# A change to a kernel

A Trainium2 kernel in raw Bass. Each change is traced through the code before it is run; then its result is given, and at the end why.

## The inputs

From the reference program:

~~~python
kernel_name = 'mk_xattn_ffn_d1_seqx_r4_3f722a'
~~~

The reference program's inputs, by name, type and shape:

~~~text
x: float32 [4, 512, 256]
ctx_1024: float32 [4, 512, 256]
L0_xattn_igate_kernel: float32 [768, 8]
L0_xattn_igate_bias: float32 [8]
L0_xattn_fgate_kernel: float32 [768, 8]
L0_xattn_fgate_bias: float32 [8]
L0_ffn_w_router: float32 [256, 32]
L0_ffn_w_gate: float32 [32, 256, 256]
L0_ffn_w_up: float32 [32, 256, 256]
L0_ffn_w_down: float32 [32, 256, 256]
~~~

## The kernel

This version passes the check below. Parts that the changes do not touch are left out, as marked.

~~~python
from contextlib import ExitStack
import concourse.bass as bass
from concourse import mybir
ALU = mybir.AluOpType
ACT = mybir.ActivationFunctionType
F32 = mybir.dt.float32
BF16 = mybir.dt.bfloat16
I32 = mybir.dt.int32
U32 = mybir.dt.uint32
AX_X = mybir.AxisListType.X
P = 128
NEG = -1.0e30
LN_EPS = 1e-5
NORM_EPS = 1e-6
def build(nc, x, ctx_in, ik, ib, fk, fb, w_router, w_gate, w_up, w_down, consts, out):
    B, S, D = x.shape
    NH = ik.shape[1]
    HD = D // NH
    H1 = HD + 1
    CH = S // P
    NT = B * CH
    G = D // P
    HG = P // HD
    E = w_gate.shape[0]
    T = B * S
    C = -(-5 * T // (4 * E))
    SLOTS = E * C
    ROW = D + 4
    CW = 96
    NSLOT = 11
    LAG = 5
    CHOSEN = LAG + CH
    xbuf = nc.dram_tensor("xbuf", [SLOTS, ROW], F32).ap()
    x_t = x.rearrange("b (c p) d -> p (b c) d", p=P)
    ctx_t = ctx_in.rearrange("b (c p) d -> p (b c) d", p=P)
    out_rows = out.rearrange("b s d -> (b s) d")
    out_t = out.rearrange("b (c p) d -> p (b c) d", p=P)
    with ExitStack() as stack:
        def sb(name, shape, dt=F32):
            return stack.enter_context(nc.sbuf_tensor(name, shape, dt))
        def psum(name, shape, dt=F32):
            return stack.enter_context(nc.psum_tensor(name, shape, dt))
        def sem(name):
            return stack.enter_context(nc.semaphore(name))
        W = sb("W", [P, NSLOT, 3, G, D])
        Wflat = W[:].rearrange("p s m g d -> p s (m g d)")
        rowsX = sb("rowsX", [P, NT, ROW])
        ctxN = sb("ctxN", [P, NT, D])
        qkT = sb("qkT", [P, 2 * G, T])
        qT, kT = qkT[:, 0:G, :], qkT[:, G:2 * G, :]
        decay = sb("decay", [P, 4, NH * P])
        xn = sb("xn", [P, 2, D])
        st1 = sb("st1", [P, NT, 6])
        mv1 = sb("mv1", [P, NT, 2])
        ve = sb("ve", [P, 4, NH * H1 + CW - H1])
        vp = sb("vp", [P, 2, NH, H1])
        carried = sb("carried", [P, NH, H1])
        hs = sb("hs", [P, 4, NH, H1])
        sq = sb("sq", [P, 2, NH, HD])
        qm = sb("qm", [P, 2, G, HG, P])
        xt = sb("xt", [P, 2, D])
        xtT = sb("xtT", [P, 2, G, P])
        base = sb("base", [P, 2, D])
        state = sb("state", [P, 2, G, HG * H1])
        fresh = sb("fresh", [P, G * HG * H1])
        tok = sb("tok", [P, CH, P])
        chdec = sb("chdec", [P, B * G, 2])
        small = sb("small", [P, 6, 2, NH])
        st2 = sb("st2", [P, 2, 6])
        bcoef = sb("bcoef", [P, 2, 2, 2])
        gsb = sb("gsb", [P, CH * 2 * B * NH])
        logits = sb("logits", [P, CH, E])
# ... lines 73 to 80 left out
        wr = sb("wr", [P, G, CW])
        bias = sb("bias", [2 * B * NH, 1])
        NC = consts.shape[1]
        cst = sb("cst", [P, NC])
# ... lines 85 to 96 left out
        R = B * NH
        gates_sb, logf, cumf, a_row, m_row, one_row = (
            Wflat[:, NSLOT - 2 + i // 3, (i % 3) * S:(i % 3 + 1) * S] for i in range(6))
        args = sb("args", [P, S])
        m_seq = Wflat[:, NSLOT - 5:NSLOT - 2, :].rearrange("p s n -> p (s n)")[:, 0:CH * NH * P].rearrange(
            "p (h c i) -> p h c i", h=NH, c=CH)
        LATE = 5
        pool_f = qkT[:].rearrange("p a t -> p (a t)")
        NR = 16
        f = [0]
        def cut(n):
            f[0] += n
            return pool_f[:, f[0] - n:f[0]]
# ... lines 110 to 117 left out
        pown = psum("pown", [P, 512])
        pearly = psum("pearly", [P, 512])
        pstate = psum("pstate", [P, 512])
        pmisc = psum("pmisc", [P, 512])
        pgate = pown[:, 0:NT * 2 * NH].rearrange("p (b c g h) -> p c g b h", b=B, c=CH, g=2)
        own = pown[:, 0:NH * H1]
        early = pearly[:, 0:NH * H1]
        def xtT_ps(n):
            return (pmisc if n <= NT - LAG else pq[:, n % 4])[:, 0:G * P]
        def log_ps(n):
            return (pmisc if n <= NT - LAG else pq[:, n % 4])[:, G * P:G * P + CW]
        cnt_ps = pmisc[:, 256 + CW:256 + CW + CH * E]
        x_in = [sem(f"x_in{b}") for b in range(B)]
        c_in = [sem(f"c_in{b}") for b in range(B)]
        cst_in, par_in, par_in2 = sem("cst_in"), sem("par_in"), sem("par_in2")
        w_in = [sem(f"w_in{s}") for s in range(NSLOT)]
        init_set, init_out = sem("init_set"), sem("init_out")
        cstb_set, ones_set = sem("cstb_set"), sem("ones_set")
        ln1_ready, xn_ready, tr1_ready, qk_copied = sem("ln1_ready"), sem("xn_ready"), sem("tr1_ready"), sem("qk_copied")
        rstd1_ready = sem("rstd1_ready")
        gates_done, gates_copied, gatesT_done, gatesT_copied = (
            sem("gates_done"), sem("gates_copied"), sem("gatesT_done"), sem("gatesT_copied"))
        softplus_ready, gate_step, args_ready, exps_ready = (
            sem("softplus_ready"), sem("gate_step"), sem("args_ready"), sem("exps_ready"))
        act_gate = sem("act_gate")
        m_ready, m_in = sem("m_ready"), [sem(f"m_in{b}") for b in range(B)]
        tokT_done, tok_ready, chsel_ready, chdec_done, chdec_ready = (
            sem("tokT_done"), sem("tok_ready"), sem("chsel_ready"), sem("chdec_done"), sem("chdec_ready"))
        mb_raw, mb_ready = sem("mb_raw"), sem("mb_ready")
        ve_ready, vp_ready = sem("ve_ready"), sem("vp_ready")
        scores_done, exp_done, c_ready = sem("scores_done"), sem("exp_done"), sem("c_ready")
        own_done, early_done, state_done, state_ready = (
            sem("own_done"), sem("early_done"), sem("state_done"), sem("state_ready"))
        fresh_ready, carried_ready, hs_ready = sem("fresh_ready"), sem("carried_ready"), sem("hs_ready")
        sq_ready, z_ready, r_ready = sem("sq_ready"), sem("z_ready"), sem("r_ready")
# ... lines 153 to 170 left out
        def chunk(n):
            return slice(n * P, (n + 1) * P)
        def n_state(n):
            return (n // CH) * (CH - 1) + min(n % CH + 1, CH - 1)
        @block.sync
        def _(sp):
            for b in range(B):
                sp.dma_start(rowsX[:, b * CH:(b + 1) * CH, 0:D], x_t[:, b * CH:(b + 1) * CH, :]).then_inc(x_in[b], 16)
                if b == 0:
                    sp.dma_start(cst[:], consts).then_inc(cst_in, 16)
                sp.dma_start(ctxN[:, b * CH:(b + 1) * CH, :], ctx_t[:, b * CH:(b + 1) * CH, :]).then_inc(c_in[b], 16)
                if b == 0:
                    with nc.allow_non_contiguous_dma(reason="small parameters"):
                        for i, kern in enumerate((ik, fk)):
                            sp.dma_start(wg_in[:, :, i, :], kern.rearrange("(a p) h -> p a h", p=P)).then_inc(par_in, 16)
            with nc.allow_non_contiguous_dma(reason="small parameters"):
                sp.wait_ge(zeros_set, 1)
                sp.dma_start(wr[:, :, 0:E], w_router.rearrange("(g p) e -> p g e", p=P)).then_inc(par_in2, 16)
                for i, bb in enumerate((ib, fb)):
                    for r in range(B):
                        lo = (i * B + r) * NH
                        sp.dma_start(bias[lo:lo + NH, :], bb.rearrange("(h a) -> h a", a=1)).then_inc(par_in2, 16)
            sp.wait_ge(init_set, 2)
            k = SLOTS // P
            sp.dma_start(xbuf.rearrange("(p k) r -> p k r", k=k),
                         xinit[:].unsqueeze(1).broadcast_to([P, k, ROW])).then_inc(init_out, 16)
            def load_expert(e):
                s = e % NSLOT
                for m, w in enumerate((w_gate, w_up, w_down)):
                    sp.dma_start(W[:, s, m, :, :], w[e].rearrange("(p g) f -> p g f", g=G)).then_inc(w_in[s], 16)
            for e in range(NSLOT - LATE):
                load_expert(e)
            def store_base(n):
                sp.wait_ge(base_ready, n + 1)
                sp.dma_start(out_t[:, n, :], base[:, n % 2, :]).then_inc(base_out[n % 2], 16)
            def spread_queries(n):
                if n == 0:
                    sp.wait_ge(zeros_set, 2)
                    sp.wait_ge(qk_copied, NT)
                if n >= 2:
                    sp.wait_ge(scores_done, n - 1)
                for h in range(HG):
                    r = slice(h * HD, (h + 1) * HD)
                    sp.dma_start(qm[r, n % 2, :, h, :], qT[r, :, chunk(n)]).then_inc(qm_in[n % 2], 16)
# ... lines 215 to 230 left out
            def load_rows(q):
                sp.dma_start(erow[0:C, 4 * q % NR:4 * q % NR + 4, :],
                             xbuf[4 * q * C:4 * (q + 1) * C, :].rearrange("(e c) r -> c e r", c=C)
                             ).then_inc(erow_in[q % 4], 16)
# ... lines 235 to 237 left out
            for e in range(E):
                if e % 4 == 3 and e // 4 + NR // 4 < E // 4:
                    for i in range(4):
                        sp.wait_ge(e_stored[i], 16 * (e // 4 + 1))
# ... lines 242 to 248 left out
        def _(pool):
            nc.gpsimd.memset(xinit[:], 0.0).then_inc(init_set, 1)
            pool.wait_ge(init_set, 1)
            nc.gpsimd.iota(xinit[:, D + 3:D + 4].bitcast(I32), pattern=[[0, 1]], base=T,
                           channel_multiplier=0).then_inc(init_set, 1)
            nc.gpsimd.iota(rowsX[:, :, D + 3].bitcast(I32), pattern=[[P, NT]], base=0,
                           channel_multiplier=1).then_inc(idset, 1)
            nc.gpsimd.memset(wr[:], 0.0).then_inc(zeros_set, 1)
            nc.gpsimd.memset(ve[:], 1.0).then_inc(ones_set, 1)
            nc.gpsimd.memset(Wflat[0:R, NSLOT - 1, 2 * S:3 * S], 1.0).then_inc(ones_set, 1)
            nc.gpsimd.memset(qm[:], 0.0).then_inc(zeros_set, 1)
            pool.wait_ge(cst_in, 16)
            for b in range(B):
                pool.wait_ge(ln1_ready, b + 1)
                v = mv1[:, b * CH:(b + 1) * CH, 1]
                nc.gpsimd.tensor_tensor(v, v, neghalf[:, 0:CH], ALU.pow).then_inc(rstd1_ready, 1)
            def broadcast_m(n, s):
                b, c = divmod(n, CH)
                pool.wait_ge(m_in[b], 16)
                if n >= 4:
                    pool.wait_ge(own_done, n - 3)
                for signal, count in ((mb_ready, n), (vp_ready, n_state(s) if s >= 0 and n > 1 else 0),
                                      (r_ready, (s - 1) // 2), (rstd_ready, (s - 2) // 2),
                                      (rows_out, 16 * CH * ((s - 3 - LAG) // CH))):
                    if count > 0:
                        pool.wait_ge(signal, count)
                v = decay[:, n % 4, :].rearrange("p (h i) -> p h i", i=P)
                nc.gpsimd.partition_broadcast(v, m_seq[32 * b:32 * b + 1, :, c, :], channels=P).then_inc(mb_raw, 1)
                pool.wait_ge(mb_raw, n + 1)
                nc.gpsimd.affine_select(out=v, in_=v, compare_op=ALU.is_ge, fill=NEG, base=0,
                                        pattern=[[0, NH], [1, P]], channel_multiplier=-1).then_inc(mb_ready, 1)
            def values(n):
                b, c = divmod(n, CH)
                pool.wait_ge(ve_ready, n + 1)
                if n_state(n) > 2:
                    pool.wait_ge(state_done, n_state(n) - 2)
                w = tok[:, c, b * NH:(b + 1) * NH].unsqueeze(2).broadcast_to([P, NH, H1])
                nc.gpsimd.tensor_tensor(vp[:, n_state(n) % 2],
                                        ve[:, n % 4, 0:NH * H1].rearrange("p (h d) -> p h d", h=NH), w,
                                        ALU.mult).then_inc(vp_ready, 1)
            pool.wait_ge(ones_set, 2)
            pool.wait_ge(zeros_set, 2)
            broadcast_m(0, 0)
            broadcast_m(1, 0)
            pool.wait_ge(tok_ready, 1)
            def scatter_rows(b):
                pool.wait_ge(slot_ready, b + 1)
                if b == 0:
                    pool.wait_ge(init_out, 16)
                    pool.wait_ge(idset, 1)
                for n in range(b * CH, (b + 1) * CH):
                    nc.gpsimd.indirect_dma_start(
                        out=xbuf, out_offset=bass.IndirectOffsetOnAxis(ap=slot[:, n:n + 1], axis=0),
                        in_=rowsX[:, n, :], in_offset=None, bounds_check=SLOTS - 1,
                        oob_is_err=False).then_inc(rows_out, 16)
            def head_scale(q):
                pool.wait_ge(z_ready, q + 1)
                nc.gpsimd.tensor_tensor(small[:, 4 + q % 2].rearrange("p c h -> p (c h)"),
                                        small[:, 2 + q % 2].rearrange("p c h -> p (c h)"), neghalf,
                                        ALU.pow).then_inc(r_ready, 1)
            def row_scale(q):
                pool.wait_ge(var_ready, q + 1)
                v = rowsX[:, 2 * q:2 * q + 2, D + 1]
                nc.gpsimd.tensor_tensor(v, v, neghalf[:, 0:2], ALU.pow).then_inc(rstd_ready, 1)
            for s in range(NT):
                if s % CH < CH - 1:
                    values(s)
                if s + 2 < NT:
                    broadcast_m(s + 2, s)
                if s >= CHOSEN + 2 and (s - CHOSEN - 2) % CH == 0:
                    scatter_rows((s - CHOSEN - 2) // CH)
                if s % 2 == 0 and s >= 2:
                    head_scale((s - 2) // 2)
                if s % 2 == 1 and s >= 3:
                    row_scale((s - 3) // 2)
            head_scale(NT // 2 - 1)
            row_scale(NT // 2 - 1)
            scatter_rows(B - 2)
            scatter_rows(B - 1)
            for i in range(2):
                pool.wait_ge(base_out[i], 16 * NT // 2)
            for e in range(E + 2):
                if e < E:
                    pool.wait_ge(e_xt, e + 1)
                    if e >= 4:
                        pool.wait_ge(e_out, e - 3)
                    nc.gpsimd.tensor_tensor(ebase[0:C, e % 4, :], erow[0:C, e % NR, 0:D], ext[0:C, e % 2, :],
                                            ALU.add).then_inc(e_base, 1)
                d = e - 2
                if d >= 0:
                    pool.wait_ge(e_out, d + 1)
                    nc.gpsimd.indirect_dma_start(
                        out=out_rows, out_offset=bass.IndirectOffsetOnAxis(
                            ap=erow[0:C, d % NR, D + 3:D + 4].bitcast(U32), axis=0),
                        in_=eout[0:C, d % 4, :], in_offset=None, bounds_check=T - 1,
                        oob_is_err=False).then_inc(e_stored[d % 4], 16)
        @block.scalar
        def _(act):
            for n in range(NT):
                act.wait_ge(tr1_ready, n + 1)
                nc.scalar.copy(qkT[:, :, chunk(n)],
                               pq[:, n % 4, :].rearrange("p (a t) -> p a t", t=P)).then_inc(qk_copied, 1)
            act.wait_ge(gatesT_copied, 1)
            nc.scalar.activation(logf[0:R, :], gates_sb[R:2 * R, :], ACT.Abs).then_inc(act_gate, 1)
            act.wait_ge(act_gate, 1)
            nc.scalar.activation(logf[0:R, :], logf[0:R, :], ACT.Exp, scale=-1.0).then_inc(act_gate, 1)
            act.wait_ge(act_gate, 2)
            nc.scalar.activation(logf[0:R, :], logf[0:R, :], ACT.Ln, bias=1.0).then_inc(softplus_ready, 1)
            act.wait_ge(args_ready, 1)
            nc.scalar.activation(args[0:3 * R, :], args[0:3 * R, :], ACT.Exp).then_inc(exps_ready, 1)
            act.wait_ge(tokT_done, 1)
            nc.scalar.copy(tok[:], pstate[:].rearrange("p (c r) -> p c r", c=CH)).then_inc(tok_ready, 1)
            act.wait_ge(tok_ready, 1)
            def values(n):
                if n % CH == 0:
                    act.wait_ge(c_in[n // CH], 16)
                if n >= 4:
                    act.wait_ge(own_done, n - 3)
                    act.wait_ge(vp_ready, n_state(n - 4))
                nc.scalar.copy(ve[:, n % 4, 0:NH * H1].rearrange("p (h d) -> p h d", h=NH)[:, :, 0:HD],
                               ctxN[:, n, :].rearrange("p (h d) -> p h d", h=NH)).then_inc(ve_ready, 1)
            act.wait_ge(ones_set, 1)
            def decay_of(n):
                b, c = divmod(n, CH)
                act.wait_ge(mb_ready, n + 1)
                for h in range(NH):
                    v = decay[:, n % 4, h * P:(h + 1) * P]
                    last = nc.scalar.activation(v, v, ACT.Exp,
                                                bias=tok[:, c, 3 * R + b * NH + h:3 * R + b * NH + h + 1])
                last.then_inc(exp_done, 1)
            def squares(q):
                act.wait_ge(hs_ready, 2 * q + 2)
                if q >= 1:
                    act.wait_ge(z_ready, q)
                nc.scalar.activation(sq[:], hs[:, 2 * (q % 2):2 * (q % 2) + 2, :, 0:HD], ACT.Square,
                                     scale=float(HD) ** -0.5).then_inc(sq_ready, 1)
            def copy_x1(n):
                act.wait_ge(xtT_done, n + 1)
                if n >= 2:
                    act.wait_ge(log_done, n - 1)
                nc.scalar.copy(xtT[:, n % 2], xtT_ps(n).rearrange("p (g t) -> p g t", g=G)).then_inc(xtT_ready, 1)
            def base_rows(n):
                act.wait_ge(coef_ready, n // 2 + 1)
                if n >= 2:
                    act.wait_ge(base_out[n % 2], 16 * (n // 2))
                nc.scalar.activation(base[:, n % 2, :], rowsX[:, n, 0:D], ACT.Identity,
                                     bias=bcoef[:, n // 2 % 2, n % 2, 1:2],
                                     scale=bcoef[:, n // 2 % 2, n % 2, 0:1]).then_inc(base_ready, 1)
            def copy_logits(n):
                act.wait_ge(log_done, n + 1)
                if n >= CH and n % CH == 0:
                    act.wait_ge(hot_ready, n // CH)
                nc.scalar.copy(logits[:, n % CH, :], log_ps(n)[:, 0:E]).then_inc(log_ready, 1)
            def exp_logits(b):
                act.wait_ge(lexp_in, b + 1)
                nc.scalar.activation(lwork[:, 1], lwork[:, 0], ACT.Exp).then_inc(lexp_ready, 1)
            values(0)
            values(1)
            decay_of(0)
            for s in range(NT):
                if s + 1 < NT:
                    decay_of(s + 1)
                if s + 2 < NT:
                    values(s + 2)
                if s >= LAG:
                    copy_x1(s - LAG)
                    base_rows(s - LAG)
                if s >= CHOSEN and (s - CHOSEN) % CH == 0:
                    exp_logits((s - CHOSEN) // CH)
                if s % 2 == 0 and s >= 2:
                    squares((s - 2) // 2)
                if s >= LAG:
                    copy_logits(s - LAG)
            n = NT - LAG
            copy_x1(n)
            squares(NT // 2 - 1)
            base_rows(n)
            copy_logits(n)
            copy_x1(n + 1)
            copy_x1(n + 2)
            exp_logits(B - 2)
            copy_logits(n + 1)
            copy_logits(n + 2)
            base_rows(n + 1)
            base_rows(n + 2)
            copy_x1(n + 3)
            copy_x1(n + 4)
            copy_logits(n + 3)
            copy_logits(n + 4)
            exp_logits(B - 1)
            base_rows(n + 3)
            base_rows(n + 4)
            for e in range(E):
                act.wait_ge(e_gu, e + 1)
                if e >= 2:
                    act.wait_ge(e_h, e - 1)
                nc.scalar.activation(esil[:, e % 2],
                                     pq[:, e % 2, 0:G * CW].rearrange("p (g c) -> p g c", g=G)[:, :, 0:C],
                                     ACT.Silu).then_inc(e_sil, 1)
        @block.tensor
        def _(pe):
            def gates(n):
                pe.wait_ge(qk_copied, n + 1)
                for i in range(2 * G):
                    last = nc.tensor.matmul(pown[:, n * 2 * NH:n * 2 * NH + CW], qkT[:, i, chunk(n)], wg[:, i, :],
                                            start=(i == 0), stop=(i == 2 * G - 1))
                last.then_inc(gates_done, 1)
            pe.wait_ge(cst_in, 16)
            for n in range(NT):
                if n % CH == 0:
                    pe.wait_ge(c_in[n // CH], 16)
                pe.wait_ge(xn_ready, n + 1)
                if n >= 4:
                    pe.wait_ge(qk_copied, n - 3)
                for i in range(2 * G):
                    src = xn[:, n % 2, i * P:(i + 1) * P] if i < G else ctxN[:, n, (i - G) * P:(i - G + 1) * P]
                    last = nc.tensor.transpose(pq[:, n % 4, i * P:(i + 1) * P], src, ident)
                last.then_inc(tr1_ready, 1)
                if n == 1:
                    pe.wait_ge(wg_ready, 3)
                if n >= 1:
                    gates(n - 1)
            gates(NT - 1)
            pe.wait_ge(gates_copied, 1)
            for c in range(CH):
                last = nc.tensor.transpose(pearly[0:2 * R, chunk(c)], gsb[:, c * 2 * R:(c + 1) * 2 * R], ident)
            last.then_inc(gatesT_done, 1)
            pe.wait_ge(exps_ready, 1)
            pe.wait_ge(args_ready, 2)
            for c in range(CH):
                last = nc.tensor.transpose(pstate[:, chunk(c)], args[:, chunk(c)], ident)
            last.then_inc(tokT_done, 1)
            pe.wait_ge(chsel_ready, 1)
            nc.tensor.matmul(pmisc[:, 0:2 * B * G], headrow[R:2 * R, :], gsb[R:2 * R, 0:2 * B * G],
                             start=True, stop=True).then_inc(chdec_done, 1)
            def scores(n):
                pe.wait_ge(qm_in[n % 2], 16 * HG * (n // 2 + 1))
                if n >= 2:
                    pe.wait_ge(c_ready, n - 1)
                for g in range(G):
                    last = nc.tensor.matmul(pq[:, 2 * (n % 2) + g, :], kT[:, g, chunk(n)],
                                            qm[:, n % 2, g].rearrange("p h i -> p (h i)"), start=True, stop=True)
                last.then_inc(scores_done, 1)
            def outputs(n):
                c = n % CH
                if c > 0:
                    pe.wait_ge(state_ready, n_state(n - 1))
                    if n_state(n - 1) > 1:
                        pe.wait_ge(carried_ready, n_state(n - 1) - 1)
                    for g in range(G):
                        w = HG * H1
                        last = nc.tensor.matmul(early[:, g * w:(g + 1) * w], qT[:, g, chunk(n)],
                                                state[:, n_state(n - 1) % 2, g, :], start=True, stop=True)
                    last.then_inc(early_done, 1)
                pe.wait_ge(c_ready, n + 1)
                pe.wait_ge(ve_ready, n + 1)
                if n == 0:
                    pe.wait_ge(gates_copied, 1)
                else:
                    pe.wait_ge(hs_ready, n)
                for h in range(NH):
                    last = nc.tensor.matmul(pown[:, h * H1:h * H1 + CW], decay[:, n % 4, h * P:(h + 1) * P],
                                            ve[:, n % 4, h * H1:h * H1 + CW], start=True, stop=True)
                last.then_inc(own_done, 1)
            def state_sum(n):
                k = n_state(n)
                pe.wait_ge(vp_ready, k)
                if k > 1:
                    pe.wait_ge(fresh_ready, k - 1)
                else:
                    pe.wait_ge(tok_ready, 1)
                w = HG * H1
                for g in range(G):
                    last = nc.tensor.matmul(pstate[:, g * w:(g + 1) * w], ctxN[:, n, g * P:(g + 1) * P],
                                            vp[:, k % 2, g * HG:(g + 1) * HG, :].rearrange("p h d -> p (h d)"),
                                            start=True, stop=True)
                last.then_inc(state_done, 1)
            def router(n):
                pe.wait_ge(xtT_ready, n + 1)
                if n == 0:
                    pe.wait_ge(par_in2, 16 * (1 + 2 * B))
                for g in range(G):
                    last = nc.tensor.matmul(log_ps(n), xtT[:, n % 2, g, :], wr[:, g, :], start=(g == 0),
                                            stop=(g == G - 1))
                last.then_inc(log_done, 1)
            def counts(b):
                pe.wait_ge(hot_ready, b + 1)
                for t in range(CH):
                    o_ = cnt_ps[:, t * E:(t + 1) * E]
                    nc.tensor.matmul(o_, ones, hotsum[:], start=True, stop=False)
                    for u in range(t):
                        nc.tensor.matmul(o_, ones, hot[:, b, u, :], start=False, stop=False)
                    last = nc.tensor.matmul(o_, tri, hot[:, b, t, :], start=False, stop=True)
                last.then_inc(cnt_done, 1)
            def transpose_x1(n):
                pe.wait_ge(xt_ready, n + 1)
                if n == 0:
                    pe.wait_ge(chdec_ready, 1)
                for g in range(G):
                    last = nc.tensor.transpose(xtT_ps(n)[:, g * P:(g + 1) * P], xt[:, n % 2, g * P:(g + 1) * P], ident)
                last.then_inc(xtT_done, 1)
            for s in range(NT):
                scores(s)
                if s >= LAG:
                    if s > LAG:
                        pe.wait_ge(log_ready, s - LAG)
                    if s > CHOSEN:
                        pe.wait_ge(cnt_read, (s - CHOSEN - 1) // CH + 1)
                    transpose_x1(s - LAG)
                if s >= 1:
                    outputs(s - 1)
                if s % CH < CH - 1:
                    state_sum(s)
                if s >= CHOSEN and (s - CHOSEN) % CH == 0:
                    pe.wait_ge(xtT_ready, s - LAG + 1)
                    counts((s - CHOSEN) // CH)
                if s >= LAG:
                    router(s - LAG)
            n = NT - LAG
            pe.wait_ge(log_ready, n)
            transpose_x1(n)
            outputs(NT - 1)
            router(n)
            pe.wait_ge(c_ready, NT)
            transpose_x1(n + 1)
            transpose_x1(n + 2)
            pe.wait_ge(log_ready, n + 1)
            counts(B - 2)
            router(n + 1)
            router(n + 2)
            transpose_x1(n + 3)
            transpose_x1(n + 4)
            router(n + 3)
# ... lines 582 to 584 left out
            def e_transpose(e):
                pe.wait_ge(e_xt, e + 1)
                if e >= 2:
                    pe.wait_ge(e_xtT, e - 1)
                bank = (pown, pearly)[e % 2]
                v = ext[0:C, e % 2, :].rearrange("c (p g) -> c g p", g=G)
                for g in range(G):
                    last = nc.tensor.transpose(bank[:, g * C:(g + 1) * C], v[:, g, :], ident[0:C, 0:C])
                last.then_inc(e_xtT_done, 1)
# ... lines 594 to 607 left out
            def e_down(e):
                pe.wait_ge(e_h, e + 1)
                if e >= 2:
                    pe.wait_ge(e_out, e - 1)
                for j in range(G):
                    last = nc.tensor.matmul(pq[0:C, 2 + e % 2, 0:D], ehT[:, e % 2, j, :], W[:, e % NSLOT, 2, j, :],
                                            start=(j == 0), stop=(j == G - 1))
                last.then_inc(e_y, 1)
            e_transpose(0)
            for e in range(E):
                if e + 1 < E:
                    e_transpose(e + 1)
                e_gate_up(e)
                if e >= 1:
                    e_down(e - 1)
            e_down(E - 1)
        @block.vector
        def _(dve):
            V = nc.vector
            V.memset(wg[:], 0.0).then_inc(wg_ready, 1)
            V.memset(hotsum[:], 0.0).then_inc(cstb_set, 1)
            def xn_of(b):
                dve.wait_ge(rstd1_ready, b + 1)
                for n in range(b * CH, (b + 1) * CH):
                    if n >= 2:
                        dve.wait_ge(tr1_ready, n - 1)
                    V.tensor_scalar(xn[:, n % 2, :], rowsX[:, n, 0:D], mv1[:, n, 0:1], mv1[:, n, 1:2],
                                    ALU.subtract, ALU.mult).then_inc(xn_ready, 1)
            for b in range(B):
                dve.wait_ge(x_in[b], 16)
                for n in range(b * CH, (b + 1) * CH):
                    V.bn_stats(st1[:, n, :], rowsX[:, n, 0:D]).then_inc(gate_step, 1)
                for n in range(b * CH, (b + 1) * CH):
                    dve.wait_ge(gate_step, CH * 2 * b + b + n - b * CH + 1)
                    V.bn_aggr(mv1[:, n, :], st1[:, n, :]).then_inc(gate_step, 1)
                dve.wait_ge(gate_step, b * (2 * CH + 1) + 2 * CH)
                v = mv1[:, b * CH:(b + 1) * CH, 1]
                V.tensor_scalar(v, v, LN_EPS, None, ALU.add).then_inc(ln1_ready, 1)
                V.engine_nop().then_inc(gate_step, 1)
                if b >= 1:
                    xn_of(b - 1)
                else:
                    dve.wait_ge(wg_ready, 1)
                    dve.wait_ge(par_in, 16 * 2)
                    wgs = wg[:, :, 0:2 * NH].rearrange("p a (i h) -> p a i h", i=2)
                    V.tensor_copy(wgs[:, 0:G], wg_in[:, 0:G]).then_inc(wg_ready, 1)
                    V.tensor_tensor(wgs[:, G:2 * G], wg_in[:, G:2 * G], wg_in[:, 2 * G:3 * G],
                                    ALU.add).then_inc(wg_ready, 1)
                    dve.wait_ge(cst_in, 16)
                    V.tensor_copy(cstb[:], tri_f).then_inc(cstb_set, 1)
            xn_of(B - 1)
            gs = [B * (2 * CH + 1)]
            def step(ins):
                gs[0] += 1
                ins.then_inc(gate_step, 1)
                dve.wait_ge(gate_step, gs[0])
            dve.wait_ge(gates_done, NT)
            for c in range(CH):
                last = V.tensor_copy(gsb[:, c * 2 * R:(c + 1) * 2 * R].rearrange("p (g b h) -> p g b h", g=2, b=B),
                                     pgate[:, c])
            last.then_inc(gates_copied, 1)
            dve.wait_ge(gatesT_done, 1)
            dve.wait_ge(par_in2, 16 * (1 + 2 * B))
            V.tensor_scalar(gates_sb[0:2 * R, :], pearly[0:2 * R, :], bias[:, 0:1], None,
                            ALU.add).then_inc(gatesT_copied, 1)
            dve.wait_ge(gatesT_copied, 1)
            step(V.tensor_scalar(cumf[0:R, :], gates_sb[R:2 * R, :], 0.0, None, ALU.min))
            dve.wait_ge(softplus_ready, 1)
            step(V.tensor_tensor(logf[0:R, :], cumf[0:R, :], logf[0:R, :], ALU.subtract))
            dve.wait_ge(ones_set, 2)
            step(V.tensor_tensor_scan(cumf[0:R, :], one_row[0:R, :], logf[0:R, :], 0.0, ALU.mult, ALU.add))
            step(V.tensor_tensor(a_row[0:R, :], gates_sb[0:R, :], cumf[0:R, :], ALU.subtract))
            step(V.tensor_tensor_scan(m_row[0:R, :], a_row[0:R, :], a_row[0:R, :], -3.0e38, ALU.max, ALU.max))
            V.tensor_scalar(one_row[0:R, :], m_row[0:R, :], -1.0, None, ALU.mult).then_inc(m_ready, 1)
            mr = m_row[0:R, :].rearrange("p (c i) -> p c i", c=CH)
            ar = a_row[0:R, :].rearrange("p (c i) -> p c i", c=CH)
            ends = mr[:, :, P - 1:P].broadcast_to([R, CH, P])
            A = args[:].rearrange("p (c i) -> p c i", c=CH)
            V.tensor_tensor(A[0:R], ar, ends, ALU.subtract)
            V.memset(A[R:2 * R, 0, :], 0.0)
            V.tensor_tensor(A[R:2 * R, 1:CH, :], mr[:, 0:CH - 1, P - 1:P].broadcast_to([R, CH - 1, P]), mr[:, 1:CH, :],
                            ALU.subtract)
# ... lines 690 to 701 left out
            def decay_scores(n):
                dve.wait_ge(scores_done, n + 1)
                dve.wait_ge(exp_done, n + 1)
                V.scalar_tensor_tensor(out=decay[:, n % 4, :],
                                       in0=pq[:, 2 * (n % 2):2 * (n % 2) + 2, :].rearrange("p g i -> p (g i)"),
                                       scalar=float(HD) ** -0.5, in1=decay[:, n % 4, :],
                                       op0=ALU.mult, op1=ALU.mult).then_inc(c_ready, 1)
            def combine(n):
# ... lines 710 to 713 left out
                if c > 0:
                    w = tok[:, c, R + b * NH:R + (b + 1) * NH].unsqueeze(2).broadcast_to([P, NH, H1])
                    dve.wait_ge(early_done, n_state(n - 1))
                    V.tensor_tensor(carried[:], early.rearrange("p (h d) -> p h d", h=NH), w,
                                    ALU.mult).then_inc(carried_ready, 1)
                    dve.wait_ge(carried_ready, n_state(n - 1))
                    dve.wait_ge(own_done, n + 1)
                    V.tensor_tensor(hs[:, n % 4], ow, carried[:], ALU.add).then_inc(hs_ready, 1)
                else:
                    dve.wait_ge(own_done, n + 1)
                    V.tensor_copy(hs[:, n % 4], ow).then_inc(hs_ready, 1)
# ... lines 725 to 728 left out
                n0 = small[:, 0]
                link(V.scalar_tensor_tensor(out=n0, in0=total, scalar=-1.0, in1=total, op0=ALU.mult, op1=ALU.max))
                link(V.tensor_tensor(n0, n0, tok[:, c:c + 2, 2 * R + b * NH:2 * R + (b + 1) * NH], ALU.max))
                link(V.tensor_scalar(n0, n0, NORM_EPS, None, ALU.add))
                link(V.tensor_tensor(n0, n0, n0, ALU.mult))
                dve.wait_ge(sq_ready, q + 1)
                link(V.tensor_reduce(small[:, 1], sq[:], AX_X, ALU.add))
                if q >= 2:
                    dve.wait_ge(r_ready, q - 1)
                V.scalar_tensor_tensor(out=small[:, 2 + q % 2], in0=n0, scalar=1e-6, in1=small[:, 1],
                                       op0=ALU.mult, op1=ALU.add).then_inc(z_ready, 1)
            links = [0]
            def link(ins):
                links[0] += 1
                ins.then_inc(route_step, 1)
                dve.wait_ge(route_step, links[0])
            def update_state(n):
                k = n_state(n)
                b, c = divmod(n, CH)
                dve.wait_ge(state_done, k)
                if c == 0:
                    if k > 1:
                        dve.wait_ge(early_done, k - 1)
                    V.tensor_tensor(state[:, k % 2].rearrange("p g w -> p (g w)"), pstate[:, 0:G * HG * H1],
                                    blockmask, ALU.mult).then_inc(fresh_ready, 1)
                    dve.wait_ge(fresh_ready, k)
                    V.engine_nop().then_inc(state_ready, 1)
                    return
                V.tensor_tensor(fresh[:], pstate[:, 0:G * HG * H1], blockmask, ALU.mult).then_inc(fresh_ready, 1)
                dve.wait_ge(fresh_ready, k)
                dve.wait_ge(early_done, max(1, k - 2))
                w = HG * H1
                for g in range(G):
                    last = V.scalar_tensor_tensor(out=state[:, k % 2, g, :], in0=state[:, (k - 1) % 2, g, :],
                                                  scalar=chdec[:, b * G + g, c - 1:c], in1=fresh[:, g * w:(g + 1) * w],
                                                  op0=ALU.mult, op1=ALU.add)
                last.then_inc(state_ready, 1)
            def residual(q):
                dve.wait_ge(r_ready, q + 1)
                r = small[:, 4 + q % 2].rearrange("p c h -> p (c h)").unsqueeze(2).broadcast_to([P, 2 * NH, HD])
                hv = hs[:, 2 * (q % 2):2 * (q % 2) + 2].rearrange("p c h d -> p (c h) d")[:, :, 0:HD]
                V.tensor_tensor(hv, hv, r, ALU.mult).then_inc(norm_step, 1)
                dve.wait_ge(norm_step, q + 1)
                xv = rowsX[:, 2 * q:2 * q + 2, 0:D]
                x3 = xv.rearrange("p c (h d) -> p c h d", h=NH)
                link(V.tensor_tensor(x3, x3, hs[:, 2 * (q % 2):2 * (q % 2) + 2, :, 0:HD], ALU.add))
                V.bn_stats(st2[:, 0, :], xv[:, 0])
                link(V.bn_stats(st2[:, 1, :], xv[:, 1]))
                V.bn_aggr(rowsX[:, 2 * q, D:D + 2], st2[:, 0, :])
                link(V.bn_aggr(rowsX[:, 2 * q + 1, D:D + 2], st2[:, 1, :]))
                v = rowsX[:, 2 * q:2 * q + 2, D + 1]
                V.tensor_scalar(v, v, LN_EPS, None, ALU.add).then_inc(var_ready, 1)
            def norm_x1(q):
# ... lines 782 to 784 left out
                for n in (2 * q, 2 * q + 1):
                    V.tensor_scalar(xt[:, n % 2, :], rowsX[:, n, 0:D], rowsX[:, n, D:D + 1],
                                    rowsX[:, n, D + 1:D + 2], ALU.subtract, ALU.mult).then_inc(xt_ready, 1)
                if q >= 2:
                    dve.wait_ge(base_ready, 2 * q - 2)
                mean, rstd = (rowsX[:, 2 * q:2 * q + 2, D + i] for i in range(2))
                V.tensor_scalar(bcoef[:, q % 2, :, 0], rstd, 1.0, None, ALU.add)
                V.scalar_tensor_tensor(out=bcoef[:, q % 2, :, 1], in0=mean, scalar=-1.0, in1=rstd,
                                       op0=ALU.mult, op1=ALU.mult).then_inc(coef_ready, 1)
            def choose(b):
                dve.wait_ge(log_ready, (b + 1) * CH)
                mx, g3, fm = rsm[:, 0, :], rsm[:, 1, :], rsm[:, 2, :]
                def wide(v):
                    return v.unsqueeze(2).broadcast_to([P, CH, E])
# ... lines 799 to 807 left out
                link(V.tensor_reduce(g3, lwork[:, 1], AX_X, ALU.add))
                link(V.reciprocal(rowsX[:, b * CH:(b + 1) * CH, D + 2], g3))
            def place(b):
                fm, pos, over, sl = (rsm[:, i, :] for i in range(2, 6))
# ... lines 812 to 825 left out
            for s in range(NT):
                if s > CHOSEN and (s - CHOSEN - 1) % CH == 0:
                    dve.wait_ge(log_ready, s - LAG)
                    place((s - CHOSEN - 1) // CH)
                decay_scores(s)
                if s >= CHOSEN and (s - CHOSEN) % CH == 0:
                    choose((s - CHOSEN) // CH)
                if s % CH < CH - 1:
                    update_state(s)
                if s >= 1:
                    combine(s - 1)
                if s % 2 == 0 and s >= 2:
                    normalizer((s - 2) // 2)
                if s % 2 == 0 and s >= 4:
                    norm_x1((s - 4) // 2)
                if s % 2 == 1 and s >= 3:
                    residual((s - 3) // 2)
            combine(NT - 1)
# ... lines 844 to 851 left out
            def e_norm(e):
                if e % 4 == 0:
                    dve.wait_ge(erow_in[e // 4 % 4], 16 * (e // NR + 1))
                if e >= 2:
                    dve.wait_ge(e_xtT_done, e - 1)
                    dve.wait_ge(e_base, e - 1)
                r = erow[0:C, e % NR, :]
                V.tensor_scalar(ext[0:C, e % 2, :], r[:, 0:D], r[:, D:D + 1], r[:, D + 1:D + 2],
                                ALU.subtract, ALU.mult).then_inc(e_xt, 1)
            def e_evac(e):
                dve.wait_ge(e_xtT_done, e + 1)
                if e >= 2:
                    dve.wait_ge(e_gu, e - 1)
                V.tensor_copy(extT[:, e % 2, :, 0:C], (pown, pearly)[e % 2][:, 0:G * C].rearrange(
                    "p (g c) -> p g c", g=G)).then_inc(e_xtT, 1)
            def e_mul(e):
                dve.wait_ge(e_sil, e + 1)
                if e >= 2:
                    dve.wait_ge(e_y, e - 1)
                V.tensor_tensor(ehT[:, e % 2],
                                pq[:, e % 2, G * CW:2 * G * CW].rearrange("p (g c) -> p g c", g=G)[:, :, 0:C],
                                esil[:, e % 2], ALU.mult).then_inc(e_h, 1)
            def e_combine(e):
                dve.wait_ge(e_y, e + 1)
                dve.wait_ge(e_base, e + 1)
                if e >= 4:
                    dve.wait_ge(e_stored[e % 4], 16 * (e // 4))
                V.scalar_tensor_tensor(out=eout[0:C, e % 4, :], in0=pq[0:C, 2 + e % 2, 0:D],
                                       scalar=erow[0:C, e % NR, D + 2:D + 3], in1=ebase[0:C, e % 4, :],
                                       op0=ALU.mult, op1=ALU.add).then_inc(e_out, 1)
# ... lines 882 to 895 left out
_INS = ['x', 'ctx_1024', 'L0_xattn_igate_kernel', 'L0_xattn_igate_bias', 'L0_xattn_fgate_kernel',
        'L0_xattn_fgate_bias', 'L0_ffn_w_router', 'L0_ffn_w_gate', 'L0_ffn_w_up', 'L0_ffn_w_down']
def shape_constants(B, D, NH, E):
    import numpy as np
    HD = D // NH
    G, HG, H1 = D // P, P // HD, HD + 1
    R = B * NH
# ... lines 903 to 905 left out
    blockmask = np.tile((p[:, None] // HD == head[None, :]) * HD ** -0.5, (1, G))
# ... lines 907 to 909 left out
    rev = np.tile(E - np.arange(E), (P, 1))
    before = (p[:, None] < p[None, :]) * 1.0
    return np.concatenate([ident, blockmask, headrow, bgmask, rev, before, np.ones((P, P)),
                           np.full((P, 2 * NH), -0.5)], axis=1).astype(np.float32)
def kernel(**inputs):
# ... lines 915 to 920 left out
    for name in _INS:
        a = _np.ascontiguousarray(inputs[name])
        arrays[f"in_{name}_dram"] = a
        args.append(nc.dram_tensor(f"in_{name}_dram", a.shape, _mybir.dt.from_np(a.dtype), kind="ExternalInput").ap())
# ... lines 925 to 927 left out
    args.append(nc.dram_tensor("in_consts_dram", c.shape, _mybir.dt.from_np(c.dtype), kind="ExternalInput").ap())
    args.append(nc.dram_tensor("out_0_dram", (b, s, d), _mybir.dt.float32, kind="ExternalOutput").ap())
# ... lines 930 to 933 left out
~~~

## The check

Each version is built for the chip and then run in the instruction-level simulator with its race detector on. The run must end, and the outputs must be finite and agree with the reference within bounds. A version can fail by a data race, a semaphore race, a deadlock, NaN or inf, wrong values, a read of memory that it has not written, or a refusal by the build. The simulator fills memory that was never written with NaN and refuses most reads of bytes that still belong to an earlier tile. The race detector takes semaphore waits and drains, with what follows from them, as order. Queue order serves between TensorE's matmuls and transposes, except in the row-tile case below; on another engine it does not order a compute instruction's write after an earlier compute instruction's read, whatever the distance. It also counts as data races, when nothing orders them, two engines on one PSUM bank and 32-partition quadrant, reads included; two matmuls from different row tiles of one tiling mode into one bank and quadrant; and two Pool instructions in which different Q7 cores both read or both write the same 16 partitions, the cores being counted from each operand's start partition. A wait on an engine's compute instruction covers its earlier compute instructions. Most reads of SBUF or PSUM bytes last written under another tensor's name are refused, padding included.

## Change 1, to the kernel above

~~~diff
--- before.py
+++ after.py
@@ -49,7 +49,7 @@
         qkT = sb("qkT", [P, 2 * G, T])
         qT, kT = qkT[:, 0:G, :], qkT[:, G:2 * G, :]
         decay = sb("decay", [P, 4, NH * P])
-        xn = sb("xn", [P, 2, D])
+        xn = decay[:, 3, :].rearrange("p (n d) -> p n d", d=D)
         st1 = sb("st1", [P, NT, 6])
         mv1 = sb("mv1", [P, NT, 2])
         ve = sb("ve", [P, 4, NH * H1 + CW - H1])
@@ -267,7 +267,7 @@
                 pool.wait_ge(m_in[b], 16)
                 if n >= 4:
                     pool.wait_ge(own_done, n - 3)
-                for signal, count in ((mb_ready, n), (vp_ready, n_state(s) if s >= 0 and n > 1 else 0),
+                for signal, count in ((mb_ready, n), (vp_ready, n_state(s + 1) if n > 1 else 0),
                                       (r_ready, (s - 1) // 2), (rstd_ready, (s - 2) // 2),
                                       (rows_out, 16 * CH * ((s - 3 - LAG) // CH))):
                     if count > 0:
@@ -310,9 +310,10 @@
                 pool.wait_ge(var_ready, q + 1)
                 v = rowsX[:, 2 * q:2 * q + 2, D + 1]
                 nc.gpsimd.tensor_tensor(v, v, neghalf[:, 0:2], ALU.pow).then_inc(rstd_ready, 1)
+            values(0)
             for s in range(NT):
-                if s % CH < CH - 1:
-                    values(s)
+                if s + 1 < NT and (s + 1) % CH < CH - 1:
+                    values(s + 1)
                 if s + 2 < NT:
                     broadcast_m(s + 2, s)
                 if s >= CHOSEN + 2 and (s - CHOSEN - 2) % CH == 0:
@@ -348,8 +349,9 @@
                 act.wait_ge(tr1_ready, n + 1)
                 nc.scalar.copy(qkT[:, :, chunk(n)],
                                pq[:, n % 4, :].rearrange("p (a t) -> p a t", t=P)).then_inc(qk_copied, 1)
-            act.wait_ge(gatesT_copied, 1)
-            nc.scalar.activation(logf[0:R, :], gates_sb[R:2 * R, :], ACT.Abs).then_inc(act_gate, 1)
+            act.wait_ge(gatesT_done, 1)
+            act.wait_ge(par_in2, 16 * (1 + 2 * B))
+            nc.scalar.activation(logf[0:R, :], pearly[R:2 * R, :], ACT.Abs, bias=bias[R:2 * R, 0:1]).then_inc(act_gate, 1)
             act.wait_ge(act_gate, 1)
             nc.scalar.activation(logf[0:R, :], logf[0:R, :], ACT.Exp, scale=-1.0).then_inc(act_gate, 1)
             act.wait_ge(act_gate, 2)
@@ -415,10 +417,10 @@
                     base_rows(s - LAG)
                 if s >= CHOSEN and (s - CHOSEN) % CH == 0:
                     exp_logits((s - CHOSEN) // CH)
+                if s >= LAG:
+                    copy_logits(s - LAG)
                 if s % 2 == 0 and s >= 2:
                     squares((s - 2) // 2)
-                if s >= LAG:
-                    copy_logits(s - LAG)
             n = NT - LAG
             copy_x1(n)
             squares(NT // 2 - 1)
@@ -461,7 +463,7 @@
                 if n >= 4:
                     pe.wait_ge(qk_copied, n - 3)
                 for i in range(2 * G):
-                    src = xn[:, n % 2, i * P:(i + 1) * P] if i < G else ctxN[:, n, (i - G) * P:(i - G + 1) * P]
+                    src = xn[:, n % 4, i * P:(i + 1) * P] if i < G else ctxN[:, n, (i - G) * P:(i - G + 1) * P]
                     last = nc.tensor.transpose(pq[:, n % 4, i * P:(i + 1) * P], src, ident)
                 last.then_inc(tr1_ready, 1)
                 if n == 1:
@@ -549,6 +551,8 @@
                 last.then_inc(xtT_done, 1)
             for s in range(NT):
                 scores(s)
+                if s % CH < CH - 1:
+                    state_sum(s)
                 if s >= LAG:
                     if s > LAG:
                         pe.wait_ge(log_ready, s - LAG)
@@ -557,8 +561,6 @@
                     transpose_x1(s - LAG)
                 if s >= 1:
                     outputs(s - 1)
-                if s % CH < CH - 1:
-                    state_sum(s)
                 if s >= CHOSEN and (s - CHOSEN) % CH == 0:
                     pe.wait_ge(xtT_ready, s - LAG + 1)
                     counts((s - CHOSEN) // CH)
@@ -629,9 +631,9 @@
             def xn_of(b):
                 dve.wait_ge(rstd1_ready, b + 1)
                 for n in range(b * CH, (b + 1) * CH):
-                    if n >= 2:
-                        dve.wait_ge(tr1_ready, n - 1)
-                    V.tensor_scalar(xn[:, n % 2, :], rowsX[:, n, 0:D], mv1[:, n, 0:1], mv1[:, n, 1:2],
+                    if n >= 4:
+                        dve.wait_ge(tr1_ready, n - 3)
+                    V.tensor_scalar(xn[:, n % 4, :], rowsX[:, n, 0:D], mv1[:, n, 0:1], mv1[:, n, 1:2],
                                     ALU.subtract, ALU.mult).then_inc(xn_ready, 1)
             for b in range(B):
                 dve.wait_ge(x_in[b], 16)
@@ -644,9 +646,10 @@
                 v = mv1[:, b * CH:(b + 1) * CH, 1]
                 V.tensor_scalar(v, v, LN_EPS, None, ALU.add).then_inc(ln1_ready, 1)
                 V.engine_nop().then_inc(gate_step, 1)
-                if b >= 1:
+                if b > 1:
                     xn_of(b - 1)
-                else:
+                elif b == 0:
+                    xn_of(0)
                     dve.wait_ge(wg_ready, 1)
                     dve.wait_ge(par_in, 16 * 2)
                     wgs = wg[:, :, 0:2 * NH].rearrange("p a (i h) -> p a i h", i=2)
@@ -666,6 +669,7 @@
                 last = V.tensor_copy(gsb[:, c * 2 * R:(c + 1) * 2 * R].rearrange("p (g b h) -> p g b h", g=2, b=B),
                                      pgate[:, c])
             last.then_inc(gates_copied, 1)
+            dve.wait_ge(act_gate, 1)
             dve.wait_ge(gatesT_done, 1)
             dve.wait_ge(par_in2, 16 * (1 + 2 * B))
             V.tensor_scalar(gates_sb[0:2 * R, :], pearly[0:2 * R, :], bias[:, 0:1], None,
@@ -746,6 +750,8 @@
                 k = n_state(n)
                 b, c = divmod(n, CH)
                 dve.wait_ge(state_done, k)
+                if k > 1:
+                    dve.wait_ge(state_ready, k - 1)
                 if c == 0:
                     if k > 1:
                         dve.wait_ge(early_done, k - 1)
~~~

### Trace

1. The hunks, in order.
   - `xn` becomes a view of `decay[:, 3, :]`, four slots of `D`.
   - `broadcast_m` waits for `vp_ready` at `n_state(s + 1)`.
   - Pool issues `values(0)` before the loop and `values(s + 1)` in trip s.
   - ACT computes Abs from `pearly[R:2 * R, :]` with bias `bias[R:2 * R, 0:1]`, after `gatesT_done` and `par_in2`.
   - ACT issues `copy_logits` before `squares`.
   - PE reads `xn[:, n % 4]`.
   - PE issues `state_sum(s)` right after `scores(s)`.
   - `xn_of` uses four slots and waits `tr1_ready, n - 3`.
   - `xn_of(0)` runs in trip b=0 and trip b=1 runs none.
   - DVE waits `act_gate, 1` before it reads `pearly`.
   - `update_state` waits `state_ready, k - 1`.

2. Shapes. `tok` is `[P, CH, P]`, filled from a 512-wide `pstate`, so CH=4. The `pq` slot holds 2·G·P=512 columns, so G=2 and D=256. Scores write HG·P=512 columns, so HG=4, HD=32 and NH=8. `tok` has 4R=128 columns, so R=32, B=4 and NT=16. `decay[:, 3, :]` holds 1024 elements, which is exactly 4·256. SBUF use falls.

3. Who else touches `decay` slot 3? Its first later writer is `broadcast_m(3, 1)`, behind `m_in[0]`. DVE waits `gates_done, NT` before the gate work that ends in `m_ready`. The last gates, which bring `gates_done` to NT, follow all 16 transposes on PE, and the Trainium skill's TensorE page says matmuls complete in program order. The DMAs that raise `m_in` are left out; their data, the negated `m_row` in `one_row`, exists only after that chain. The bytes PE reads are written by DVE under the name `decay`, so the name rule holds.

4. Slot reuse in `xn_of`. For n=4 the wait is `tr1_ready` ≥ 1, so the transpose of row 0 is done. For n=15 it is ≥ 12, the transpose of row 11, slot 3. PE reads `n % 4` behind `xn_ready, n + 1`. Both sides agree.

5. Which `xn_of` calls remain? b=0 runs 0, b=1 none, b=2 runs 1, b=3 runs 2, and the tail runs 3. Could `xn_of(0)` block? It needs `rstd1_ready` 1, which Pool gives after `cst_in` and `ln1_ready` 1. Rows 0 to 3 wait for no transpose, so the `wg` copies follow and release PE's `wg_ready, 3` at n=1. `xn_of(1)` needs at most `tr1_ready` 4, past that point. The `gate_step` numbers are untouched, because `xn_of` never increments it. No cycle forms here.

6. The Abs. `par_in2` receives 1+2B=9 DMAs of 16, and ACT waits for all 144. `pearly[32:64, :]` is filled by the four transposes before `gatesT_done`. The bias pointer covers the same partitions 32 to 63. ACT may read PSUM, and |x + bias| equals the earlier Abs of `gates_sb`. Do two engines meet in the `pearly` bank? ACT reads it after `gatesT_done`; DVE reads it only after `act_gate` 1, which that Abs raises on completion. PE writes it next in `early`, behind `state_ready`. ACT raises `act_gate` a second time only after waiting for the first. ACT needs PE, and PE needs `gates_copied`, which DVE raises before its new wait: no deadlock.

7. `logf` is now written before `gates_sb` is copied. They are different column ranges (i=1 and i=0) of slot 9. Expert loads issued early fill slots 0 to 5 only. DVE touches `logf` after `softplus_ready`.

8. Pool order. Trip 0: `values(0)`, `values(1)`, then `broadcast_m(2, 0)` with `vp_ready` ≥ `n_state(1)`=2: two were issued. Trip 2: `values(3)` is skipped, and `n_state(3)`=3 matches values 0, 1, 2. Trip 13: `n_state(14)`=12, the last one. So every earlier `values` is complete before `partition_broadcast` reads with shifted cores. In the other direction `mb_raw` is waited before later Pool work. The `r_ready` and `rstd_ready` counts still match, since those calls kept their places relative to broadcasts.

9. Can the earlier `values(s + 1)` stall Pool? It waits `ve_ready` s+2, made in ACT trip s-1 behind `decay_of(s)`, whose broadcast was issued in Pool trip s-2. Its `state_done` at latest concerns `state_sum(s - 1)`, fed by `values(s - 1)` in Pool trip s-2. `head_scale` now sits behind it, but its consumer `residual` runs in DVE trip s+1. At s=11 `values(12)` needs `state_done` 8, which is n=9, PE trip 9. It clears.

10. `state_sum` before `outputs`. PE trip 2: `state_sum(2)`, k=3, waits `fresh_ready` 2. DVE's `update_state(1)` raises that before it waits `early_done` 1, and that early matmul comes later in PE trip 2. No cycle. At n=4, k=4: `state_sum(4)` needs `fresh_ready` 3 from DVE trip 2, and `update_state(4)` then needs `early_done` 3 from `outputs(3)` in PE trip 4, which needs only DVE trip 3. It clears too.

11. Does `state_done` now cover less? DVE rewrites `fresh` and a `state` slot that earlier DVE instructions read. `dve.wait_ge(state_ready, k - 1)` stands before both writes, so those reads are complete. The slot's PE reader is covered by `early_done`. `pstate` is protected by `fresh_ready, k - 1`, and `vp` by `state_done` itself.

12. `norm_x1` rewrites `xt` read by `transpose_x1(s - 5)` in PE trip s, which `state_done` once covered. Part of `norm_x1` is left out, but `combine(s - 1)` runs earlier in the same DVE trip and waits `own_done` s, issued after that transpose. Closed on printed lines.

13. `copy_logits` before `squares`. At s=8, `copy_logits(3)` needs `router(3)` in PE trip 8, behind `outputs(7)`, which needs `hs_ready` 7 from DVE trip 7. DVE's normalizer(3) waits for `squares(3)` but PE does not need it there. At s=9, `copy_logits(4)` needs `hot_ready` 1 from `choose(0)`, whose printed dependency `exp_logits(0)` precedes it on ACT. DVE reaches trip 9 because `squares(3)` finished in ACT trip 8. s=13 repeats this with `hot_ready` 2. The inside of `choose` and `place` is partly left out.

14. Does `log_ready` no longer cover `squares` matter? `squares` reads `hs` and writes `sq`. `residual` rewrites `hs` after `r_ready`, which follows `z_ready` and so `sq_ready`. The next `squares` waits `z_ready, q`. Nothing leaned on `log_ready`.

15. Forecast: no fault is found. The riskiest new access is the rewrite of `fresh` and `state` after the PE reorder, closed by `dve.wait_ge(state_ready, k - 1)`; next is the shared `pearly` bank, closed by `dve.wait_ge(act_gate, 1)`. The version is expected to pass.

Verdict before the run: it passes the check (chance of passing: 88 in 100).

### Result

The version passed the check.

## Why change 1 passed

A near version failed with a data race:

~~~text
RaceCondition: Single-core race (core 0)
WRITE(fresh) without proper synchronization with prior op READ(fresh) which is DVE instruction #85, but this WRITE is only synchronized with DVE instructions through #84.
Prior Instruction I-2846 : DVE TensorScalarPtr wait:S[early_done]>=1 out=[dt.float32@state_set:[[528, 128], [1, 132]]] in=[dt.float32@state_set+264:[[528, 128], [1, 132]], dt.float32@chdec_set:[[16, 128], [1, 1]], dt.float32@fresh_set:[[264, 128], [1, 132]]] op0=AluOpType.mult reverse0=False op1=AluOpType.add reverse1=False apply_transpose=False is_tensor_scalar_addr=False is_scalar_tensor_tensor=True is_tensor_tensor_scan=False negate_second_output=False 
[cut]
~~~

From that version to this one (the hunks that bear on the fault; 6 others are left out):

~~~diff
--- before.py
+++ after.py
@@ -748,4 +751,6 @@
                 b, c = divmod(n, CH)
                 dve.wait_ge(state_done, k)
+                if k > 1:
+                    dve.wait_ge(state_ready, k - 1)
                 if c == 0:
                     if k > 1:
~~~

The riskiest move puts `state_sum(s)` before `outputs(s - 1)` on PE. In the old order `state_done` came after `pe.wait_ge(hs_ready, n)` of `outputs(s - 1)`. `combine(s - 2)` raises that count in DVE trip s-1, after `update_state(s - 1)`, so `state_done` also covered the reads of `fresh` there. In the new order the nearest such wait, from s=3 on, belongs to `outputs(s - 2)` and covers only `update_state(s - 2)`; at s=2 there is none, since `outputs(0)` waits for `gates_copied` instead. `fresh_ready, k - 1` covers the write of `fresh`, not the two reads that follow it.

The near version's message shows this. Its read waits `early_done` ≥ 1 and reads `state` at +264 to write at +0, which is k=2, n=1. The write is likely the `fresh` write of k=3, synchronized through #84, while the read is #85. The added `dve.wait_ge(state_ready, k - 1)` waits on the last of those reads and so covers both. The rule comes from the checker's description and the message: outside TensorE, queue order does not order a compute instruction's write after an earlier compute instruction's read. Whether the near version would misbehave on a chip is not run.

The trace in hindsight. The forecast was right. Step 11 decided it: it asked what `state_done` stopped covering and quoted the line that closes it, though without tracing the lost cover to `hs_ready`. Recounted: `n_state(14)` is 12, `state_sum(9)` is k=8, `par_in2` reaches 144. The message's 132 and 264 confirm HG·H1=4·33 and G=2 of step 2, and the `chdec` stride 16 fits B=4. Steps 3, 13 and 14 rested partly on left-out lines (the `m_in` DMAs, `choose` and `place`, `normalizer`). The pass settles, for the simulator, the doubts about deadlock in steps 5, 6, 9, 10 and 13 and about the shared `pearly` bank in step 6.

To carry over. When a producer is moved earlier on its queue, list the waits that no longer precede its signal, and check whether the signal's waiter relied on them to cover its own engine's earlier reads before it rewrites a single buffer.
